# Low-rank path moved past layer 0: adapter product weighed by the layer-0 matrix and accumulated straight into the output bank, with the matching buffers, semaphores and engine schedules reworked

A Trainium2 kernel in raw Bass, reviewed for correctness before it was run.

## The reference

~~~python
import numpy as np
import jax
import jax.numpy as jnp
def _softmax(x, axis=-1):
    return jax.nn.softmax(x, axis=axis)
def _gelu(x):
    return jax.nn.gelu(x, approximate=True)
def _silu(x):
    return jax.nn.silu(x)
def _sigmoid(x):
    return jax.nn.sigmoid(x)
def _layernorm(x, axis=-1, eps=1e-05):
    m = jnp.mean(x, axis=axis, keepdims=True)
    v = jnp.var(x, axis=axis, keepdims=True)
    return (x - m) / jnp.sqrt(v + eps)
def _scatter_add(tgt, idx, src, axis=0):
    return tgt.at[idx].add(src)
def _segment_sum(src, seg, n):
    return jax.ops.segment_sum(src, seg, n)
kernel_name = 'mk_cond_resid_d2_seqx_r4_1a746b'
def setup_inputs(seed: int=0):
    np.random.seed(seed)
    _w = jnp.asarray
    def _rec_inputs():
        import jax
        import jax.numpy as jnp
        _rk = jax.random.key(seed)
        x = -7.109e-05 + 0.9999 * jax.random.normal(jax.random.fold_in(_rk, 1), (32, 64, 512), jnp.float32)
        _lenS = 64 - jax.random.randint(jax.random.fold_in(_rk, 7), (32,), 0, max(1, 64 // 4) + 1, jnp.int32)
        _lenS2 = 64 - jax.random.randint(jax.random.fold_in(_rk, 8), (32,), 0, max(1, 64 // 4) + 1, jnp.int32)
        itok_B_1_198 = jax.random.randint(jax.random.fold_in(_rk, 11), (32,), 1, 199, jnp.int32)
        itok_B_0_6 = jax.random.randint(jax.random.fold_in(_rk, 12), (32,), 0, 7, jnp.int32)
        return (x, itok_B_1_198, itok_B_0_6)
    x, itok_B_1_198, itok_B_0_6 = _rec_inputs()
    def _L0_cond_setup():
        import jax, jax.numpy as jnp
        import numpy as np
        B, C, T = (128, 64, 512)
        S, D = (200, 64)
        key = jax.random.key(seed)
        k1, k2, k3 = jax.random.split(key, 3)
        x = jax.random.normal(k1, (B, C, T), dtype=jnp.float32)
        conditions = jax.random.randint(k2, (B,), 0, S, dtype=jnp.int64)
        weights = jax.random.normal(k3, (S, C, D), dtype=jnp.float32) / jnp.sqrt(jnp.float32(C))
        return {'x': x, 'conditions': conditions, 'weights': weights}
    _L0_cond_all = _L0_cond_setup()
    _L0_cond_in = {k: v for k, v in _L0_cond_all.items() if k in ('weights',)}
    del _L0_cond_all
    def _L1_cond_setup():
        import jax, jax.numpy as jnp
        import numpy as np
        B, T, D_IN, D_OUT = (16, 512, 512, 512)
        N_ADAPTERS, RANK = (8, 16)
        key = jax.random.key(seed)
        k_x, k_w, k_a, k_b, k_s, k_idx = jax.random.split(key, 6)
        x = jax.random.normal(k_x, (B, T, D_IN), dtype=jnp.float32)
        W = jax.random.normal(k_w, (D_OUT, D_IN), dtype=jnp.float32) * (1.0 / np.sqrt(D_IN))
        A = jax.random.normal(k_a, (N_ADAPTERS, RANK, D_IN), dtype=jnp.float32) * 0.02
        Bm = jax.random.normal(k_b, (N_ADAPTERS, D_OUT, RANK), dtype=jnp.float32) * 0.02
        scalings = jnp.ones((N_ADAPTERS,), dtype=jnp.float32)
        adapter_idx = jax.random.randint(k_idx, (B,), 0, N_ADAPTERS, dtype=jnp.int32)
        return {'x': x, 'W': W, 'A': A, 'Bm': Bm, 'scalings': scalings, 'adapter_idx': adapter_idx}
    _L1_cond_all = _L1_cond_setup()
    _L1_cond_in = {k: v for k, v in _L1_cond_all.items() if k in ('W', 'A', 'Bm', 'scalings')}
    del _L1_cond_all
    return {'x': x, 'itok_B_1_198': itok_B_1_198, 'itok_B_0_6': itok_B_0_6, 'L0_cond_weights': _L0_cond_in['weights'], 'L1_cond_W': _L1_cond_in['W'], 'L1_cond_A': _L1_cond_in['A'], 'L1_cond_Bm': _L1_cond_in['Bm'], 'L1_cond_scalings': _L1_cond_in['scalings']}
def reference(x, itok_B_1_198, itok_B_0_6, L0_cond_weights, L1_cond_W, L1_cond_A, L1_cond_Bm, L1_cond_scalings):
    import jax
    import jax.numpy as jnp
    def _L0_cond_ref(x, conditions, weights):
        import jax, jax.numpy as jnp
        import numpy as np
        B, C, T = (128, 64, 512)
        S, D = (200, 64)
        w = weights[conditions]
        return jnp.einsum('bct,bcd->bdt', x, w)
    def _L1_cond_ref(x, W, A, Bm, scalings, adapter_idx):
        import jax, jax.numpy as jnp
        import numpy as np
        B, T, D_IN, D_OUT = (16, 512, 512, 512)
        N_ADAPTERS, RANK = (8, 16)
        H = jnp.einsum('btd,od->bto', x, W)
        A_b = A[adapter_idx]
        B_b = Bm[adapter_idx]
        s_b = scalings[adapter_idx]
        xa = jnp.einsum('btd,brd->btr', x, A_b)
        delta = jnp.einsum('btr,bor->bto', xa, B_b)
        delta = jax.lax.stop_gradient(delta * s_b[:, None, None])
        return H + delta
    x = x + _L0_cond_ref(x, itok_B_1_198, L0_cond_weights)
    x = x + _L1_cond_ref(x, L1_cond_W, L1_cond_A, L1_cond_Bm, L1_cond_scalings, itok_B_0_6)
    return x
_drawn_inputs = setup_inputs
def setup_inputs(seed=0):
    import zlib
    import numpy as np
    out = dict(_drawn_inputs(seed))
    spreads = {'L1_cond_scalings': (1.0, 0.2)}
    factors = {}
    for name, (base, spread) in spreads.items():
        noise = np.random.default_rng([zlib.crc32(name.encode()), seed]).standard_normal(out[name].shape)
        drawn = base * np.exp(spread * noise) if base else spread * noise
        out[name] = jnp.asarray(drawn.astype(out[name].dtype))
    for name, factor in factors.items():
        out[name] = (out[name] * factor).astype(out[name].dtype)
    return out
~~~

## The kernel before

This version passed the check below.

~~~python
from contextlib import ExitStack
import concourse.bass as bass
from concourse import mybir
def adapted_residual_kernel(nc, xt, indices, w0, w_t, a_t, b_t, scales, out):
    fp32 = mybir.dt.float32
    fp32r = mybir.dt.float32r
    int32 = mybir.dt.int32
    ALU = mybir.AluOpType
    ACT = mybir.ActivationFunctionType
    ds = bass.ds
    TILES, P, WIDTH = xt.shape
    C = w0.shape[1]
    PER = P // C
    K = WIDTH // P
    ADAPTERS, RANK, OUT = b_t.shape
    AC = PER * RANK
    ROW = AC + OUT + AC
    HALF = (OUT + AC) // 2
    BANK = 512
    GROUPS = 4
    XBUFS = 3
    BBUFS = 4
    WARM_UP = 9
    READ = 2
    AHEAD = 6
    FIRST = (AC, 0)
    A_BANK = (1, 0)
    A_AT = BANK - HALF
    Z_PARTS = (((BANK - HALF, 0, HALF), (0, HALF, OUT - HALF)),
               ((BANK - HALF + AC, 0, HALF - AC), (0, HALF - AC, HALF)))
    BANK_AT = (BANK - HALF, 0)
    HH, HL, LH = 0, 1, 2
    PRODUCTS = [(n, k) for n in (HH, LH, HL) for k in range(K)]
    BATCHES = ((0, 1), (1, 2)) + tuple((t, t + 2) for t in range(2, TILES, 2))
    BATCH_OF = [next(i for i, (a, b) in enumerate(BATCHES) if a <= t < b) for t in range(TILES)]
    ctx = ExitStack()
    with ctx:
        def sb(name, shape, dt):
            return ctx.enter_context(nc.sbuf_tensor(name, shape, dt))
        def ps(name, shape):
            return ctx.enter_context(nc.psum_tensor(name, shape, fp32))
        def sem(name):
            return ctx.enter_context(nc.semaphore(name))
        index_sb = sb("index_sb", [1, 2, TILES * PER], int32)
        ident = sb("ident", [P, P], fp32)
        ident_r = sb("ident_r", [P, P], fp32r)
        own_rank = sb("own_rank", [P, AC], fp32)
        low_rows = sb("low_rows", [P, 1], fp32)
        scale_sb = sb("scale_sb", [P, ADAPTERS], fp32)
        warm = sb("warm", [1, 2], fp32)
        w_raw = sb("w_raw", [P, K, OUT], fp32)
        moving = sb("moving", [P, 2, K, ROW], fp32r)
        a_raw = sb("a_raw", [P, ADAPTERS, K * RANK], fp32)
        a_scaled = sb("a_scaled", [P, ADAPTERS, K * RANK], fp32)
        a_table = sb("a_table", [P, ADAPTERS, 2, K * RANK], fp32r)
        b_raw = sb("b_raw", [P, BBUFS, OUT], fp32)
        b_high = sb("b_high", [P, 2, OUT], fp32r)
        b_stack = sb("b_stack", [P, 2, OUT], fp32r)
        x_raw = sb("x_raw", [P, TILES, WIDTH], fp32)
        x_high = sb("x_high", [P, XBUFS, WIDTH], fp32r)
        x_low = sb("x_low", [P, XBUFS, WIDTH], fp32r)
        w0_sb = sb("w0_sb", [P, TILES, P], fp32)
        w0_high = sb("w0_high", [P, TILES, P], fp32r)
        w0_low = sb("w0_low", [P, TILES, P], fp32r)
        low_rank = sb("low_rank", [P, AC], fp32)
        low_rank_parts = sb("low_rank_parts", [P, PER, 2, 2, RANK], fp32r)
        low_rank_t = sb("low_rank_t", [P, 2, P], fp32r)
        z_high = sb("z_high", [P, 2, OUT], fp32r)
        z_low = sb("z_low", [P, 2, OUT], fp32r)
        out_sb = sb("out_sb", [P, TILES, OUT], fp32)
        z_ps = [ps(f"z_ps{i}", [P, 2, BANK]) for i in range(2)]
        out_ps = [ps(f"out_ps{i}", [P, OUT]) for i in range(2)]
        turned_ps = [ps(f"turned_ps{i}", [P, BANK]) for i in range(2)]
        index_loaded = sem("index_loaded")
        x_loaded = [sem(f"x_loaded{t}") for t in range(TILES)]
        w_loaded = [sem(f"w_loaded{k}") for k in range(K)]
        a_loaded = sem("a_loaded")
        scales_loaded = sem("scales_loaded")
        b_loaded = [sem(f"b_loaded{i}") for i in range(BBUFS)]
        w0_loaded = [sem(f"w0_loaded{i}") for i in range(len(BATCHES))]
        ident_step = sem("ident_step")
        ident_ready = sem("ident_ready")
        ident_r_ready = sem("ident_r_ready")
        own_rank_ready = sem("own_rank_ready")
        warm_ready = sem("warm_ready")
        w0_cleared = sem("w0_cleared")
        w_diag = sem("w_diag")
        w_high_ready = sem("w_high_ready")
        w_low_ready = sem("w_low_ready")
        a_scaled_ready = sem("a_scaled_ready")
        a_high_ready = sem("a_high_ready")
        a_ready = sem("a_ready")
        a_cols_ready = sem("a_cols_ready")
        b_high_ready = sem("b_high_ready")
        low_rows_ready = sem("low_rows_ready")
        b_stack_ready = sem("b_stack_ready")
        x_high_ready = sem("x_high_ready")
        x_low_ready = sem("x_low_ready")
        w0_added = sem("w0_added")
        w0_high_ready = sem("w0_high_ready")
        w0_low_ready = sem("w0_low_ready")
        low_rank_done = sem("low_rank_done")
        low_rank_masked = sem("low_rank_masked")
        parts_high_ready = sem("parts_high_ready")
        parts_ready = sem("parts_ready")
        turned = sem("turned")
        low_rank_ready = sem("low_rank_ready")
        z_done = sem("z_done")
        z_high_ready = sem("z_high_ready")
        z_low_ready = sem("z_low_ready")
        out_done = sem("out_done")
        out_ready = sem("out_ready")
        last_ready = sem("last_ready")
        stored = sem("stored")
        block = ctx.enter_context(nc.Block())
        def read_indices(eng, kind, t, count, tiles):
            _, values = nc.values_load_multi_w_load_instructions(
                index_sb[0:1, kind, PER * t:PER * (t + tiles)], engines=(eng.engine,), min_val=0, max_val=count - 1)
            return [values[PER * i:PER * (i + 1)] for i in range(tiles)]
        def z_part(t, bank):
            at, col, n = Z_PARTS[t % 2][bank]
            return z_ps[t % 2][:, bank, at:at + n], col, n
        @block.sync
        def _(sync):
            def load_x(t):
                sync.dma_start(x_raw[:, t, :], xt[t]).then_inc(x_loaded[t], 16)
            def load_w(k):
                sync.dma_start(w_raw[:, k, :], w_t[k * P:(k + 1) * P, :]).then_inc(w_loaded[k], 16)
            def load_w0(which, t):
                for s in range(PER):
                    sync.dma_start(w0_sb[s * C:(s + 1) * C, t, s * C:(s + 1) * C],
                                   w0[ds(which[s], 1), :, :].rearrange("a c d -> (a c) d"),
                                   ).then_inc(w0_loaded[BATCH_OF[t]], 16)
            def store(t):
                sync.wait_ge(out_ready, t + 1)
                sync.dma_start(out[PER * t:PER * (t + 1), :, :].rearrange("s c l -> (s c) l"),
                               out_sb[:, t, :]).then_inc(stored, 16)
            sync.dma_start(index_sb[:], indices.rearrange("(a i) n -> a i n", a=1)).then_inc(index_loaded, 16)
            load_x(0)
            load_w(2)
            load_w(3)
            sync.wait_ge(index_loaded, 16)
            which = read_indices(sync, 0, 0, w0.shape[0], READ)
            sync.wait_ge(w0_cleared, 1)
            load_w0(which[0], 0)
            load_x(1)
            load_w0(which[1], 1)
            load_x(2)
            which = read_indices(sync, 0, 2, w0.shape[0], READ)
            load_w0(which[0], 2)
            load_w0(which[1], 3)
            load_x(3)
            for t in range(4, TILES):
                if t % READ == 0:
                    which = read_indices(sync, 0, t, w0.shape[0], READ)
                load_x(t)
                load_w0(which[t % READ], t)
                if t >= AHEAD:
                    store(t - AHEAD)
            for t in range(TILES - AHEAD, TILES - 1):
                store(t)
            last = TILES - 1
            sync.wait_ge(last_ready, 1)
            sync.dma_start(out[PER * last:, :, OUT // 2:].rearrange("s c l -> (s c) l"),
                           out_sb[:, last, OUT // 2:]).then_inc(stored, 16)
        @block.gpsimd
        def _(pool):
            nc.gpsimd.memset(ident[:], 0.0).then_inc(ident_step, 1)
            pool.wait_ge(ident_step, 1)
            nc.gpsimd.affine_select(out=ident[:], in_=ident[:], compare_op=ALU.not_equal, fill=1.0,
                                    base=0, pattern=[[-1, P]], channel_multiplier=1).then_inc(ident_ready, 1)
            def add_diagonal(k):
                pool.wait_ge(w_loaded[k], 16)
                diag = w_raw[:, k, k * P:(k + 1) * P]
                nc.gpsimd.tensor_tensor(out=diag, in0=diag, in1=ident[:], op=ALU.add).then_inc(w_diag, 1)
            def take_a(which, t):
                at = 0 if t % 2 else AC + OUT
                if t >= 2:
                    pool.wait_ge(low_rank_done, t - 1)
                for s in range(PER):
                    dst = moving[:, :, :, at + s * RANK:at + (s + 1) * RANK].rearrange("p h k r -> p (h k) r")
                    src = a_table[:, ds(which[s], 1), :, :].rearrange("p a h (k r) -> p (a h k) r", k=K)
                    nc.gpsimd.tensor_copy(dst, src.bitcast(fp32)).then_inc(a_cols_ready, 1)
            def load_b(which, t):
                if t >= BBUFS:
                    pool.wait_ge(b_stack_ready, t - BBUFS + 1)
                for s in range(PER):
                    pool.dma_start(b_raw[s * C:(s + 1) * C, t % BBUFS, :],
                                   b_t[ds(which[s], 1), :, :].to_broadcast([GROUPS, RANK, OUT]),
                                   ).then_inc(b_loaded[t % BBUFS], 16)
            def add_identity(i):
                first, end = BATCHES[i]
                pool.wait_ge(w0_loaded[i], 16 * PER * (end - first))
                every = ident[:].rearrange("p (a q) -> p a q", a=1).to_broadcast([P, end - first, P])
                nc.gpsimd.tensor_tensor(out=w0_sb[:, first:end, :], in0=w0_sb[:, first:end, :], in1=every,
                                        op=ALU.add).then_inc(w0_added, 1)
            pool.wait_ge(ident_ready, 1)
            pool.wait_ge(index_loaded, 16)
            which = read_indices(pool, 1, 0, ADAPTERS, READ)
            for k in range(K):
                add_diagonal(k)
            load_b(which[0], 0)
            pool.wait_ge(a_ready, 1)
            take_a(which[0], 0)
            load_b(which[1], 1)
            add_identity(0)
            take_a(which[1], 1)
            add_identity(1)
            for t in range(2, TILES):
                if t % READ == 0:
                    which = read_indices(pool, 1, t, ADAPTERS, READ)
                load_b(which[t % READ], t)
                take_a(which[t % READ], t)
                if t % 2:
                    add_identity(BATCH_OF[t])
        @block.scalar
        def _(act):
            def load_w(k):
                act.dma_start(w_raw[:, k, :], w_t[k * P:(k + 1) * P, :]).then_inc(w_loaded[k], 16)
            load_w(0)
            load_w(1)
            act.dma_start(a_raw[:], a_t).then_inc(a_loaded, 16)
            act.dma_start(scale_sb[:], scales.rearrange("(a n) -> a n", a=1).to_broadcast([P, ADAPTERS]),
                          ).then_inc(scales_loaded, 16)
            act.wait_ge(warm_ready, 1)
            nc.scalar.activation(warm[0:1, 1:2], warm[0:1, 0:1], ACT.Copy)
            def high_of_w(k):
                act.wait_ge(w_diag, k + 1)
                nc.scalar.activation(moving[:, 0, k, AC:AC + OUT], w_raw[:, k, :], ACT.Copy).then_inc(w_high_ready, 1)
            def high_of_z(t):
                for bank in range(2):
                    z, col, n = z_part(t, bank)
                    act.wait_ge(z_done, 2 * t + bank + 1)
                    if bank == 0 and t >= 2:
                        act.wait_ge(out_done, t - 1)
                    nc.scalar.activation(z_high[:, t % 2, col:col + n], z, ACT.Copy).then_inc(z_high_ready, 1)
            def high_of_b(t):
                act.wait_ge(b_loaded[t % BBUFS], 16 * PER * (t // BBUFS + 1))
                if t >= 2:
                    act.wait_ge(b_stack_ready, t - 1)
                nc.scalar.activation(b_high[:, t % 2, :], b_raw[:, t % BBUFS, :], ACT.Copy,
                                     scale=low_rows[:, 0:1]).then_inc(b_high_ready, 1)
            def high_of_x(t):
                act.wait_ge(x_loaded[t], 16)
                if t >= XBUFS:
                    act.wait_ge(z_done, 2 * (t - XBUFS) + 1)
                nc.scalar.activation(x_high[:, t % XBUFS, :], x_raw[:, t, :], ACT.Copy).then_inc(x_high_ready, 1)
            def take_turned(t):
                act.wait_ge(turned, t + 1)
                nc.scalar.activation(low_rank_t[:, t % 2, :], turned_ps[t % 2][:, 0:P],
                                     ACT.Copy).then_inc(low_rank_ready, 1)
            def take_out(t):
                act.wait_ge(out_done, t + 1)
                nc.scalar.activation(out_sb[:, t, :], out_ps[t % 2][:], ACT.Copy).then_inc(out_ready, 1)
            high_of_w(0)
            high_of_w(1)
            high_of_w(2)
            high_of_w(3)
            act.wait_ge(a_scaled_ready, 1)
            nc.scalar.activation(a_table[:, :, 0, :], a_scaled[:], ACT.Copy).then_inc(a_high_ready, 1)
            act.wait_ge(low_rows_ready, 1 + PER)
            high_of_b(0)
            take_turned(0)
            high_of_x(2)
            high_of_z(0)
            high_of_b(1)
            take_turned(1)
            high_of_x(3)
            for t in range(2, TILES):
                high_of_z(t - 1)
                if t == 2:
                    take_out(0)
                high_of_b(t)
                if t + 2 < TILES:
                    high_of_x(t + 2)
                take_turned(t)
                take_out(t - 1)
            last = TILES - 1
            high_of_z(last)
            act.wait_ge(out_done, last + 1)
            nc.scalar.activation(out_sb[:, last, 0:OUT // 2], out_ps[last % 2][:, 0:OUT // 2],
                                 ACT.Copy).then_inc(out_ready, 1)
            act.wait_ge(out_ready, TILES)
            act.dma_start(out[PER * last:, :, 0:OUT // 2].rearrange("s c l -> (s c) l"),
                          out_sb[:, last, 0:OUT // 2]).then_inc(stored, 16)
            act.wait_ge(stored, 16 * (TILES + 1))
        @block.vector
        def _(dve):
            nc.vector.memset(w0_sb[:], 0.0).then_inc(w0_cleared, 1)
            nc.vector.memset(warm[:], 0.0).then_inc(warm_ready, 1)
            nc.vector.memset(own_rank[:], 0.0).then_inc(own_rank_ready, 1)
            nc.vector.memset(low_rows[:], 0.0).then_inc(low_rows_ready, 1)
            dve.wait_ge(own_rank_ready, 1)
            for s in range(PER):
                nc.vector.memset(own_rank[s * C:(s + 1) * C, s * RANK:(s + 1) * RANK], 1.0).then_inc(own_rank_ready, 1)
            dve.wait_ge(low_rows_ready, 1)
            for s in range(PER):
                nc.vector.memset(low_rows[s * C + C // 2:(s + 1) * C, :], 1.0).then_inc(low_rows_ready, 1)
            dve.wait_ge(ident_ready, 1)
            nc.vector.tensor_copy(ident_r[:], ident[:]).then_inc(ident_r_ready, 1)
            def high_of_x(t):
                dve.wait_ge(x_loaded[t], 16)
                if t >= XBUFS:
                    dve.wait_ge(z_done, 2 * (t - XBUFS) + 1)
                nc.vector.tensor_copy(x_high[:, t % XBUFS, :], x_raw[:, t, :]).then_inc(x_high_ready, 1)
            def low_of_x(t):
                dve.wait_ge(x_high_ready, t + 1)
                nc.vector.tensor_tensor(out=x_low[:, t % XBUFS, :], in0=x_raw[:, t, :],
                                        in1=x_high[:, t % XBUFS, :].bitcast(fp32),
                                        op=ALU.subtract).then_inc(x_low_ready, 1)
            def low_of_w(k):
                dve.wait_ge(w_high_ready, k + 1)
                nc.vector.tensor_tensor(out=moving[:, 1, k, AC:AC + OUT], in0=w_raw[:, k, :],
                                        in1=moving[:, 0, k, AC:AC + OUT].bitcast(fp32),
                                        op=ALU.subtract).then_inc(w_low_ready, 1)
            def split_w0(i):
                first, end = BATCHES[i]
                dve.wait_ge(w0_added, i + 1)
                nc.vector.tensor_copy(w0_high[:, first:end, :], w0_sb[:, first:end, :]).then_inc(w0_high_ready, 1)
                dve.wait_ge(w0_high_ready, i + 1)
                nc.vector.tensor_tensor(out=w0_low[:, first:end, :], in0=w0_sb[:, first:end, :],
                                        in1=w0_high[:, first:end, :].bitcast(fp32),
                                        op=ALU.subtract).then_inc(w0_low_ready, 1)
            def low_of_z(t):
                for bank in range(2):
                    z, col, n = z_part(t, bank)
                    dve.wait_ge(z_high_ready, 2 * t + bank + 1)
                    if bank == 0 and t >= 2:
                        dve.wait_ge(out_done, t - 1)
                    nc.vector.tensor_tensor(out=z_low[:, t % 2, col:col + n], in0=z,
                                            in1=z_high[:, t % 2, col:col + n].bitcast(fp32),
                                            op=ALU.subtract).then_inc(z_low_ready, 1)
            def low_of_b(t):
                dve.wait_ge(b_high_ready, t + 1)
                if t >= 2:
                    dve.wait_ge(z_done, 2 * (t - 1))
                nc.vector.tensor_tensor(out=b_stack[:, t % 2, :], in0=b_raw[:, t % BBUFS, :],
                                        in1=b_high[:, t % 2, :].bitcast(fp32),
                                        op=ALU.subtract).then_inc(b_stack_ready, 1)
            def split_low_rank(t):
                dve.wait_ge(low_rank_done, t + 1)
                nc.vector.tensor_tensor(out=low_rank[:], in0=z_ps[t % 2][:, A_BANK[t % 2], A_AT:A_AT + AC],
                                        in1=own_rank[:], op=ALU.mult).then_inc(low_rank_masked, 1)
                if t:
                    dve.wait_ge(turned, t)
                dve.wait_ge(low_rank_masked, t + 1)
                twice = low_rank[:].rearrange("p (s h r) -> p s h r", s=PER, h=1).to_broadcast([P, PER, 2, RANK])
                nc.vector.tensor_copy(low_rank_parts[:, :, :, 0, :], twice).then_inc(parts_high_ready, 1)
                dve.wait_ge(parts_high_ready, t + 1)
                nc.vector.tensor_tensor(out=low_rank_parts[:, :, :, 1, :], in0=twice,
                                        in1=low_rank_parts[:, :, :, 0, :].bitcast(fp32),
                                        op=ALU.subtract).then_inc(parts_ready, 1)
            high_of_x(0)
            low_of_x(0)
            low_of_w(0)
            low_of_w(1)
            dve.wait_ge(a_loaded, 16)
            dve.wait_ge(scales_loaded, 16)
            every = scale_sb[:].rearrange("p (a q) -> p a q", q=1).to_broadcast([P, ADAPTERS, K * RANK])
            nc.vector.tensor_tensor(out=a_scaled[:], in0=a_raw[:], in1=every, op=ALU.mult).then_inc(a_scaled_ready, 1)
            low_of_w(2)
            low_of_w(3)
            dve.wait_ge(a_high_ready, 1)
            nc.vector.tensor_tensor(out=a_table[:, :, 1, :], in0=a_scaled[:],
                                    in1=a_table[:, :, 0, :].bitcast(fp32),
                                    op=ALU.subtract).then_inc(a_ready, 1)
            high_of_x(1)
            low_of_x(1)
            split_w0(0)
            dve.wait_ge(own_rank_ready, 1 + PER)
            split_low_rank(0)
            low_of_b(0)
            low_of_x(2)
            split_w0(1)
            split_low_rank(1)
            low_of_z(0)
            low_of_b(1)
            low_of_x(3)
            for t in range(2, TILES):
                low_of_z(t - 1)
                split_low_rank(t)
                low_of_b(t)
                if t + 2 < TILES:
                    low_of_x(t + 2)
                if t % 2 == 0:
                    split_w0(BATCH_OF[t])
            last = TILES - 1
            low_of_z(last)
            dve.wait_ge(out_ready, TILES)
            nc.vector.tensor_copy(out_sb[:, last, OUT // 2:], out_ps[last % 2][:, OUT // 2:]).then_inc(last_ready, 1)
        @block.tensor
        def _(pe):
            def products(t, bank, which):
                at = FIRST[t % 2] + bank * HALF
                for n, k in which:
                    x = x_low if n == LH else x_high
                    if (n, k) == (HH, 0):
                        pe.wait_ge(x_high_ready, t + 1)
                    if (n, k) == (LH, 0):
                        pe.wait_ge(x_low_ready, t + 1)
                    if t == 0:
                        pe.wait_ge(w_low_ready if n == HL else w_high_ready, k + 1)
                    last = nc.tensor.matmul(z_ps[t % 2][:, bank, BANK_AT[bank]:BANK_AT[bank] + HALF],
                                            x[:, t % XBUFS, k * P:(k + 1) * P],
                                            moving[:, int(n == HL), k, at:at + HALF],
                                            start=((n, k) == PRODUCTS[0]), stop=((n, k) == PRODUCTS[-1]))
                return last
            def low_rank_bank(t):
                pe.wait_ge(a_cols_ready, PER * (t + 1))
                if t >= 2:
                    pe.wait_ge(z_low_ready, 2 * (t - 1))
                products(t, A_BANK[t % 2], PRODUCTS).then_inc(low_rank_done, 1)
            def turn(t):
                if t == 0:
                    pe.wait_ge(ident_r_ready, 1)
                pe.wait_ge(parts_ready, t + 1)
                if t >= 2:
                    pe.wait_ge(low_rank_ready, t - 1)
                nc.tensor.matmul(turned_ps[t % 2][:, 0:P], low_rank_parts[:].rearrange("p s q h r -> p (s q h r)"),
                                 ident_r[:], start=True, stop=True).then_inc(turned, 1)
            def delta(t):
                pe.wait_ge(low_rank_ready, t + 1)
                pe.wait_ge(b_stack_ready, t + 1)
                for bank in range(2):
                    z, col, n = z_part(t, bank)
                    nc.tensor.matmul(z, low_rank_t[:, t % 2, :], b_stack[:, t % 2, col:col + n],
                                     start=False, stop=True, skip_group_check=True).then_inc(z_done, 1)
            def layer0(t):
                pe.wait_ge(z_high_ready, 2 * (t + 1))
                pe.wait_ge(w0_high_ready, BATCH_OF[t] + 1)
                pe.wait_ge(w0_low_ready, BATCH_OF[t] + 1)
                if t >= 2:
                    pe.wait_ge(out_ready, t - 1)
                nc.tensor.matmul(out_ps[t % 2][:], w0_high[:, t, :], z_high[:, t % 2, :], start=True, stop=False)
                nc.tensor.matmul(out_ps[t % 2][:], w0_low[:, t, :], z_high[:, t % 2, :], start=False, stop=False)
                pe.wait_ge(z_low_ready, 2 * (t + 1))
                nc.tensor.matmul(out_ps[t % 2][:], w0_high[:, t, :], z_low[:, t % 2, :],
                                 start=False, stop=True).then_inc(out_done, 1)
            pe.wait_ge(ident_ready, 1)
            for _ in range(WARM_UP):
                nc.tensor.matmul(turned_ps[1][:, 0:P], ident[:], ident[:], start=True, stop=True)
            products(0, 1 - A_BANK[0], PRODUCTS[0:2 * K])
            pe.wait_ge(a_cols_ready, PER)
            products(0, A_BANK[0], PRODUCTS).then_inc(low_rank_done, 1)
            products(0, 1 - A_BANK[0], PRODUCTS[2 * K:])
            pe.wait_ge(a_cols_ready, PER * 2)
            products(1, A_BANK[1], PRODUCTS[0:K])
            turn(0)
            products(1, A_BANK[1], PRODUCTS[K:]).then_inc(low_rank_done, 1)
            products(1, 1 - A_BANK[1], PRODUCTS[0:2 * K])
            turn(1)
            delta(0)
            products(1, 1 - A_BANK[1], PRODUCTS[2 * K:])
            delta(1)
            layer0(0)
            for t in range(2, TILES):
                low_rank_bank(t)
                products(t, 1 - A_BANK[t % 2], PRODUCTS[0:2 * K])
                turn(t)
                layer0(t - 1)
                products(t, 1 - A_BANK[t % 2], PRODUCTS[2 * K:])
                delta(t)
            layer0(TILES - 1)
def kernel(x, itok_B_1_198, itok_B_0_6, L0_cond_weights, L1_cond_W, L1_cond_A, L1_cond_Bm, L1_cond_scalings):
    import numpy as np
    import concourse.bacc as bacc
    from concourse import mybir as mb
    from concourse.bass_utils import run_bass_kernel_spmd
    n_adapters, rank, d_in = L1_cond_A.shape
    samples, c, _ = x.shape
    P = 128
    K = d_in // P
    per = P // c
    arrays = {
        "xt": np.asarray(x).reshape(samples // per, P, K, P).transpose(0, 3, 2, 1).reshape(samples // per, P, d_in),
        "indices": np.stack([np.asarray(itok_B_1_198), np.asarray(itok_B_0_6)]),
        "w0": np.asarray(L0_cond_weights),
        "w_t": np.asarray(L1_cond_W).T,
        "a_t": np.asarray(L1_cond_A).reshape(n_adapters, rank, K, P).transpose(3, 0, 2, 1).reshape(P, n_adapters, K * rank),
        "b_t": np.asarray(L1_cond_Bm).transpose(0, 2, 1),
        "scales": np.asarray(L1_cond_scalings),
    }
    arrays = {name: np.ascontiguousarray(a) for name, a in arrays.items()}
    out_shape = np.asarray(x).shape
    nc = bacc.Bacc("TRN2", target_bir_lowering=False, num_devices=1)
    args = [nc.dram_tensor(name, a.shape, mb.dt.from_np(a.dtype), kind="ExternalInput").ap()
            for name, a in arrays.items()]
    args.append(nc.dram_tensor("out", out_shape, mb.dt.float32, kind="ExternalOutput").ap())
    adapted_residual_kernel(nc, *args)
    result = run_bass_kernel_spmd(nc, [arrays], core_ids=[0])
    return result.results[0]["out"]
~~~

## The change

The old kernel transposed the masked low-rank product on TensorE and added its delta into the z banks before z could be split. The new one uses linearity: it multiplies the masked, group-replicated low-rank product by `w0_sb` in fp32, which gives a result that is already transposed. That result is split into high and low groups and accumulated against `b_stack` inside `layer0`. Each z bank can then be split as soon as its own products finish, so the z semaphores are kept per part (A bank and W bank) and the engine orders are rearranged to match.

~~~diff
--- before.py
+++ after.py
@@ -42,11 +42,11 @@
         def sem(name):
             return ctx.enter_context(nc.semaphore(name))
         index_sb = sb("index_sb", [1, 2, TILES * PER], int32)
         ident = sb("ident", [P, P], fp32)
-        ident_r = sb("ident_r", [P, P], fp32r)
-        own_rank = sb("own_rank", [P, AC], fp32)
+        own_rank = sb("own_rank", [P, PER, GROUPS, RANK], fp32)
         low_rows = sb("low_rows", [P, 1], fp32)
+        low_groups = sb("low_groups", [P, 1], fp32)
         scale_sb = sb("scale_sb", [P, ADAPTERS], fp32)
         warm = sb("warm", [1, 2], fp32)
         w_raw = sb("w_raw", [P, K, OUT], fp32)
         moving = sb("moving", [P, 2, K, ROW], fp32r)
@@ -61,17 +61,17 @@
         x_low = sb("x_low", [P, XBUFS, WIDTH], fp32r)
         w0_sb = sb("w0_sb", [P, TILES, P], fp32)
         w0_high = sb("w0_high", [P, TILES, P], fp32r)
         w0_low = sb("w0_low", [P, TILES, P], fp32r)
-        low_rank = sb("low_rank", [P, AC], fp32)
-        low_rank_parts = sb("low_rank_parts", [P, PER, 2, 2, RANK], fp32r)
-        low_rank_t = sb("low_rank_t", [P, 2, P], fp32r)
+        low_rank = sb("low_rank", [P, 2, PER, GROUPS, RANK], fp32)
+        v_high = sb("v_high", [P, 2, P], fp32r)
+        v_stack = sb("v_stack", [P, 2, P], fp32r)
         z_high = sb("z_high", [P, 2, OUT], fp32r)
         z_low = sb("z_low", [P, 2, OUT], fp32r)
         out_sb = sb("out_sb", [P, TILES, OUT], fp32)
         z_ps = [ps(f"z_ps{i}", [P, 2, BANK]) for i in range(2)]
         out_ps = [ps(f"out_ps{i}", [P, OUT]) for i in range(2)]
-        turned_ps = [ps(f"turned_ps{i}", [P, BANK]) for i in range(2)]
+        v_ps = [ps(f"v_ps{i}", [P, BANK]) for i in range(2)]
         index_loaded = sem("index_loaded")
         x_loaded = [sem(f"x_loaded{t}") for t in range(TILES)]
         w_loaded = [sem(f"w_loaded{k}") for k in range(K)]
         a_loaded = sem("a_loaded")
@@ -79,9 +79,8 @@
         b_loaded = [sem(f"b_loaded{i}") for i in range(BBUFS)]
         w0_loaded = [sem(f"w0_loaded{i}") for i in range(len(BATCHES))]
         ident_step = sem("ident_step")
         ident_ready = sem("ident_ready")
-        ident_r_ready = sem("ident_r_ready")
         own_rank_ready = sem("own_rank_ready")
         warm_ready = sem("warm_ready")
         w0_cleared = sem("w0_cleared")
         w_diag = sem("w_diag")
@@ -92,33 +91,38 @@
         a_ready = sem("a_ready")
         a_cols_ready = sem("a_cols_ready")
         b_high_ready = sem("b_high_ready")
         low_rows_ready = sem("low_rows_ready")
+        low_groups_ready = sem("low_groups_ready")
         b_stack_ready = sem("b_stack_ready")
         x_high_ready = sem("x_high_ready")
         x_low_ready = sem("x_low_ready")
         w0_added = sem("w0_added")
         w0_high_ready = sem("w0_high_ready")
         w0_low_ready = sem("w0_low_ready")
-        low_rank_done = sem("low_rank_done")
-        low_rank_masked = sem("low_rank_masked")
-        parts_high_ready = sem("parts_high_ready")
-        parts_ready = sem("parts_ready")
-        turned = sem("turned")
+        a_bank_done = sem("a_bank_done")
+        w_bank_done = sem("w_bank_done")
         low_rank_ready = sem("low_rank_ready")
-        z_done = sem("z_done")
-        z_high_ready = sem("z_high_ready")
-        z_low_ready = sem("z_low_ready")
+        v_done = sem("v_done")
+        v_high_ready = sem("v_high_ready")
+        v_ready = sem("v_ready")
+        z_high_ready = [sem("z_high_a_ready"), sem("z_high_w_ready")]
+        z_low_ready = [sem("z_low_a_ready"), sem("z_low_w_ready")]
         out_done = sem("out_done")
         out_ready = sem("out_ready")
         last_ready = sem("last_ready")
         stored = sem("stored")
+        A_PART, W_PART = 0, 1
+        bank_done = [a_bank_done, w_bank_done]
         block = ctx.enter_context(nc.Block())
         def read_indices(eng, kind, t, count, tiles):
             _, values = nc.values_load_multi_w_load_instructions(
                 index_sb[0:1, kind, PER * t:PER * (t + tiles)], engines=(eng.engine,), min_val=0, max_val=count - 1)
             return [values[PER * i:PER * (i + 1)] for i in range(tiles)]
-        def z_part(t, bank):
+        def bank_of(t, part):
+            return A_BANK[t % 2] if part == A_PART else 1 - A_BANK[t % 2]
+        def z_part(t, part):
+            bank = bank_of(t, part)
             at, col, n = Z_PARTS[t % 2][bank]
             return z_ps[t % 2][:, bank, at:at + n], col, n
         @block.sync
         def _(sync):
@@ -175,9 +179,9 @@
                 nc.gpsimd.tensor_tensor(out=diag, in0=diag, in1=ident[:], op=ALU.add).then_inc(w_diag, 1)
             def take_a(which, t):
                 at = 0 if t % 2 else AC + OUT
                 if t >= 2:
-                    pool.wait_ge(low_rank_done, t - 1)
+                    pool.wait_ge(a_bank_done, t - 1)
                 for s in range(PER):
                     dst = moving[:, :, :, at + s * RANK:at + (s + 1) * RANK].rearrange("p h k r -> p (h k) r")
                     src = a_table[:, ds(which[s], 1), :, :].rearrange("p a h (k r) -> p (a h k) r", k=K)
                     nc.gpsimd.tensor_copy(dst, src.bitcast(fp32)).then_inc(a_cols_ready, 1)
@@ -226,15 +230,16 @@
             nc.scalar.activation(warm[0:1, 1:2], warm[0:1, 0:1], ACT.Copy)
             def high_of_w(k):
                 act.wait_ge(w_diag, k + 1)
                 nc.scalar.activation(moving[:, 0, k, AC:AC + OUT], w_raw[:, k, :], ACT.Copy).then_inc(w_high_ready, 1)
-            def high_of_z(t):
-                for bank in range(2):
-                    z, col, n = z_part(t, bank)
-                    act.wait_ge(z_done, 2 * t + bank + 1)
-                    if bank == 0 and t >= 2:
-                        act.wait_ge(out_done, t - 1)
-                    nc.scalar.activation(z_high[:, t % 2, col:col + n], z, ACT.Copy).then_inc(z_high_ready, 1)
+            def high_of_z(t, part):
+                z, col, n = z_part(t, part)
+                act.wait_ge(bank_done[part], t + 1)
+                if part == A_PART:
+                    act.wait_ge(low_rank_ready, t + 1)
+                if t >= 2:
+                    act.wait_ge(out_done, t - 1)
+                nc.scalar.activation(z_high[:, t % 2, col:col + n], z, ACT.Copy).then_inc(z_high_ready[part], 1)
             def high_of_b(t):
                 act.wait_ge(b_loaded[t % BBUFS], 16 * PER * (t // BBUFS + 1))
                 if t >= 2:
                     act.wait_ge(b_stack_ready, t - 1)
@@ -242,14 +247,16 @@
                                      scale=low_rows[:, 0:1]).then_inc(b_high_ready, 1)
             def high_of_x(t):
                 act.wait_ge(x_loaded[t], 16)
                 if t >= XBUFS:
-                    act.wait_ge(z_done, 2 * (t - XBUFS) + 1)
+                    act.wait_ge(w_bank_done, t - XBUFS + 1)
                 nc.scalar.activation(x_high[:, t % XBUFS, :], x_raw[:, t, :], ACT.Copy).then_inc(x_high_ready, 1)
-            def take_turned(t):
-                act.wait_ge(turned, t + 1)
-                nc.scalar.activation(low_rank_t[:, t % 2, :], turned_ps[t % 2][:, 0:P],
-                                     ACT.Copy).then_inc(low_rank_ready, 1)
+            def high_of_v(t):
+                act.wait_ge(v_done, t + 1)
+                if t >= 2:
+                    act.wait_ge(v_ready, t - 1)
+                nc.scalar.activation(v_high[:, t % 2, :], v_ps[t % 2][:, 0:P], ACT.Copy,
+                                     scale=low_groups[:, 0:1]).then_inc(v_high_ready, 1)
             def take_out(t):
                 act.wait_ge(out_done, t + 1)
                 nc.scalar.activation(out_sb[:, t, :], out_ps[t % 2][:], ACT.Copy).then_inc(out_ready, 1)
             high_of_w(0)
@@ -258,26 +265,30 @@
             high_of_w(3)
             act.wait_ge(a_scaled_ready, 1)
             nc.scalar.activation(a_table[:, :, 0, :], a_scaled[:], ACT.Copy).then_inc(a_high_ready, 1)
             act.wait_ge(low_rows_ready, 1 + PER)
+            high_of_z(0, A_PART)
             high_of_b(0)
-            take_turned(0)
+            high_of_z(0, W_PART)
+            act.wait_ge(low_groups_ready, 1)
             high_of_x(2)
-            high_of_z(0)
+            high_of_v(0)
+            high_of_z(1, A_PART)
             high_of_b(1)
-            take_turned(1)
             high_of_x(3)
+            high_of_v(1)
+            last = TILES - 1
             for t in range(2, TILES):
-                high_of_z(t - 1)
-                if t == 2:
-                    take_out(0)
+                high_of_z(t - 1, W_PART)
                 high_of_b(t)
                 if t + 2 < TILES:
                     high_of_x(t + 2)
-                take_turned(t)
+                high_of_z(t, A_PART)
+                high_of_v(t)
+                if t == 2:
+                    take_out(0)
                 take_out(t - 1)
-            last = TILES - 1
-            high_of_z(last)
+            high_of_z(last, W_PART)
             act.wait_ge(out_done, last + 1)
             nc.scalar.activation(out_sb[:, last, 0:OUT // 2], out_ps[last % 2][:, 0:OUT // 2],
                                  ACT.Copy).then_inc(out_ready, 1)
             act.wait_ge(out_ready, TILES)
@@ -291,18 +302,20 @@
             nc.vector.memset(own_rank[:], 0.0).then_inc(own_rank_ready, 1)
             nc.vector.memset(low_rows[:], 0.0).then_inc(low_rows_ready, 1)
             dve.wait_ge(own_rank_ready, 1)
             for s in range(PER):
-                nc.vector.memset(own_rank[s * C:(s + 1) * C, s * RANK:(s + 1) * RANK], 1.0).then_inc(own_rank_ready, 1)
+                nc.vector.memset(own_rank[s * C:(s + 1) * C, s, :, :], 1.0).then_inc(own_rank_ready, 1)
             dve.wait_ge(low_rows_ready, 1)
             for s in range(PER):
                 nc.vector.memset(low_rows[s * C + C // 2:(s + 1) * C, :], 1.0).then_inc(low_rows_ready, 1)
             dve.wait_ge(ident_ready, 1)
-            nc.vector.tensor_copy(ident_r[:], ident[:]).then_inc(ident_r_ready, 1)
+            odd_groups = ident[:].rearrange("p (a q r) -> p q a r", q=2, r=RANK)[:, 1, :, :]
+            nc.vector.tensor_reduce(out=low_groups[:], in_=odd_groups, axis=mybir.AxisListType.XY,
+                                    op=ALU.add).then_inc(low_groups_ready, 1)
             def high_of_x(t):
                 dve.wait_ge(x_loaded[t], 16)
                 if t >= XBUFS:
-                    dve.wait_ge(z_done, 2 * (t - XBUFS) + 1)
+                    dve.wait_ge(w_bank_done, t - XBUFS + 1)
                 nc.vector.tensor_copy(x_high[:, t % XBUFS, :], x_raw[:, t, :]).then_inc(x_high_ready, 1)
             def low_of_x(t):
                 dve.wait_ge(x_high_ready, t + 1)
                 nc.vector.tensor_tensor(out=x_low[:, t % XBUFS, :], in0=x_raw[:, t, :],
@@ -320,37 +333,38 @@
                 dve.wait_ge(w0_high_ready, i + 1)
                 nc.vector.tensor_tensor(out=w0_low[:, first:end, :], in0=w0_sb[:, first:end, :],
                                         in1=w0_high[:, first:end, :].bitcast(fp32),
                                         op=ALU.subtract).then_inc(w0_low_ready, 1)
-            def low_of_z(t):
-                for bank in range(2):
-                    z, col, n = z_part(t, bank)
-                    dve.wait_ge(z_high_ready, 2 * t + bank + 1)
-                    if bank == 0 and t >= 2:
-                        dve.wait_ge(out_done, t - 1)
-                    nc.vector.tensor_tensor(out=z_low[:, t % 2, col:col + n], in0=z,
-                                            in1=z_high[:, t % 2, col:col + n].bitcast(fp32),
-                                            op=ALU.subtract).then_inc(z_low_ready, 1)
+            def low_of_z(t, part):
+                z, col, n = z_part(t, part)
+                dve.wait_ge(z_high_ready[part], t + 1)
+                if t >= 2:
+                    dve.wait_ge(out_done, t - 1)
+                nc.vector.tensor_tensor(out=z_low[:, t % 2, col:col + n], in0=z,
+                                        in1=z_high[:, t % 2, col:col + n].bitcast(fp32),
+                                        op=ALU.subtract).then_inc(z_low_ready[part], 1)
             def low_of_b(t):
                 dve.wait_ge(b_high_ready, t + 1)
                 if t >= 2:
-                    dve.wait_ge(z_done, 2 * (t - 1))
+                    dve.wait_ge(out_done, t - 1)
                 nc.vector.tensor_tensor(out=b_stack[:, t % 2, :], in0=b_raw[:, t % BBUFS, :],
                                         in1=b_high[:, t % 2, :].bitcast(fp32),
                                         op=ALU.subtract).then_inc(b_stack_ready, 1)
-            def split_low_rank(t):
-                dve.wait_ge(low_rank_done, t + 1)
-                nc.vector.tensor_tensor(out=low_rank[:], in0=z_ps[t % 2][:, A_BANK[t % 2], A_AT:A_AT + AC],
-                                        in1=own_rank[:], op=ALU.mult).then_inc(low_rank_masked, 1)
-                if t:
-                    dve.wait_ge(turned, t)
-                dve.wait_ge(low_rank_masked, t + 1)
-                twice = low_rank[:].rearrange("p (s h r) -> p s h r", s=PER, h=1).to_broadcast([P, PER, 2, RANK])
-                nc.vector.tensor_copy(low_rank_parts[:, :, :, 0, :], twice).then_inc(parts_high_ready, 1)
-                dve.wait_ge(parts_high_ready, t + 1)
-                nc.vector.tensor_tensor(out=low_rank_parts[:, :, :, 1, :], in0=twice,
-                                        in1=low_rank_parts[:, :, :, 0, :].bitcast(fp32),
-                                        op=ALU.subtract).then_inc(parts_ready, 1)
+            def take_low_rank(t):
+                dve.wait_ge(a_bank_done, t + 1)
+                if t >= 2:
+                    dve.wait_ge(v_done, t - 1)
+                u = z_ps[t % 2][:, A_BANK[t % 2], A_AT:A_AT + AC]
+                each = u.rearrange("p (s g r) -> p s g r", s=PER, g=1).to_broadcast([P, PER, GROUPS, RANK])
+                nc.vector.tensor_tensor(out=low_rank[:, t % 2], in0=each, in1=own_rank[:],
+                                        op=ALU.mult).then_inc(low_rank_ready, 1)
+            def low_of_v(t):
+                dve.wait_ge(v_high_ready, t + 1)
+                if t >= 2:
+                    dve.wait_ge(out_done, t - 1)
+                nc.vector.tensor_tensor(out=v_stack[:, t % 2, :], in0=v_ps[t % 2][:, 0:P],
+                                        in1=v_high[:, t % 2, :].bitcast(fp32),
+                                        op=ALU.subtract).then_inc(v_ready, 1)
             high_of_x(0)
             low_of_x(0)
             low_of_w(0)
             low_of_w(1)
@@ -367,31 +381,38 @@
             high_of_x(1)
             low_of_x(1)
             split_w0(0)
             dve.wait_ge(own_rank_ready, 1 + PER)
-            split_low_rank(0)
+            take_low_rank(0)
+            low_of_z(0, A_PART)
             low_of_b(0)
+            low_of_z(0, W_PART)
+            split_w0(1)
             low_of_x(2)
-            split_w0(1)
-            split_low_rank(1)
-            low_of_z(0)
+            low_of_v(0)
+            take_low_rank(1)
+            low_of_z(1, A_PART)
             low_of_b(1)
             low_of_x(3)
+            low_of_v(1)
+            last = TILES - 1
             for t in range(2, TILES):
-                low_of_z(t - 1)
-                split_low_rank(t)
+                low_of_z(t - 1, W_PART)
                 low_of_b(t)
+                take_low_rank(t)
+                low_of_z(t, A_PART)
                 if t + 2 < TILES:
                     low_of_x(t + 2)
+                low_of_v(t)
                 if t % 2 == 0:
                     split_w0(BATCH_OF[t])
-            last = TILES - 1
-            low_of_z(last)
+            low_of_z(last, W_PART)
             dve.wait_ge(out_ready, TILES)
             nc.vector.tensor_copy(out_sb[:, last, OUT // 2:], out_ps[last % 2][:, OUT // 2:]).then_inc(last_ready, 1)
         @block.tensor
         def _(pe):
-            def products(t, bank, which):
+            def products(t, part, which):
+                bank = bank_of(t, part)
                 at = FIRST[t % 2] + bank * HALF
                 for n, k in which:
                     x = x_low if n == LH else x_high
                     if (n, k) == (HH, 0):
@@ -404,63 +425,59 @@
                                             x[:, t % XBUFS, k * P:(k + 1) * P],
                                             moving[:, int(n == HL), k, at:at + HALF],
                                             start=((n, k) == PRODUCTS[0]), stop=((n, k) == PRODUCTS[-1]))
                 return last
-            def low_rank_bank(t):
+            def a_bank(t):
                 pe.wait_ge(a_cols_ready, PER * (t + 1))
                 if t >= 2:
-                    pe.wait_ge(z_low_ready, 2 * (t - 1))
-                products(t, A_BANK[t % 2], PRODUCTS).then_inc(low_rank_done, 1)
-            def turn(t):
-                if t == 0:
-                    pe.wait_ge(ident_r_ready, 1)
-                pe.wait_ge(parts_ready, t + 1)
-                if t >= 2:
-                    pe.wait_ge(low_rank_ready, t - 1)
-                nc.tensor.matmul(turned_ps[t % 2][:, 0:P], low_rank_parts[:].rearrange("p s q h r -> p (s q h r)"),
-                                 ident_r[:], start=True, stop=True).then_inc(turned, 1)
-            def delta(t):
+                    pe.wait_ge(z_low_ready[A_PART], t - 1)
+                products(t, A_PART, PRODUCTS).then_inc(a_bank_done, 1)
+            def w_bank(t, first, end):
+                if first == 0 and t >= 2:
+                    pe.wait_ge(z_low_ready[W_PART], t - 1)
+                last = products(t, W_PART, PRODUCTS[first:end])
+                if end == len(PRODUCTS):
+                    last.then_inc(w_bank_done, 1)
+            def weigh_low_rank(t):
                 pe.wait_ge(low_rank_ready, t + 1)
-                pe.wait_ge(b_stack_ready, t + 1)
-                for bank in range(2):
-                    z, col, n = z_part(t, bank)
-                    nc.tensor.matmul(z, low_rank_t[:, t % 2, :], b_stack[:, t % 2, col:col + n],
-                                     start=False, stop=True, skip_group_check=True).then_inc(z_done, 1)
+                pe.wait_ge(w0_added, BATCH_OF[t] + 1)
+                if t >= 2:
+                    pe.wait_ge(v_ready, t - 1)
+                nc.tensor.matmul(v_ps[t % 2][:, 0:P], low_rank[:, t % 2].rearrange("p s g r -> p (s g r)"),
+                                 w0_sb[:, t, :], start=True, stop=True).then_inc(v_done, 1)
             def layer0(t):
-                pe.wait_ge(z_high_ready, 2 * (t + 1))
-                pe.wait_ge(w0_high_ready, BATCH_OF[t] + 1)
                 pe.wait_ge(w0_low_ready, BATCH_OF[t] + 1)
+                pe.wait_ge(z_high_ready[A_PART], t + 1)
+                pe.wait_ge(z_high_ready[W_PART], t + 1)
                 if t >= 2:
                     pe.wait_ge(out_ready, t - 1)
                 nc.tensor.matmul(out_ps[t % 2][:], w0_high[:, t, :], z_high[:, t % 2, :], start=True, stop=False)
                 nc.tensor.matmul(out_ps[t % 2][:], w0_low[:, t, :], z_high[:, t % 2, :], start=False, stop=False)
-                pe.wait_ge(z_low_ready, 2 * (t + 1))
+                pe.wait_ge(v_ready, t + 1)
+                pe.wait_ge(b_stack_ready, t + 1)
+                nc.tensor.matmul(out_ps[t % 2][:], v_stack[:, t % 2, :], b_stack[:, t % 2, :], start=False, stop=False)
+                pe.wait_ge(z_low_ready[A_PART], t + 1)
+                pe.wait_ge(z_low_ready[W_PART], t + 1)
                 nc.tensor.matmul(out_ps[t % 2][:], w0_high[:, t, :], z_low[:, t % 2, :],
                                  start=False, stop=True).then_inc(out_done, 1)
             pe.wait_ge(ident_ready, 1)
             for _ in range(WARM_UP):
-                nc.tensor.matmul(turned_ps[1][:, 0:P], ident[:], ident[:], start=True, stop=True)
-            products(0, 1 - A_BANK[0], PRODUCTS[0:2 * K])
-            pe.wait_ge(a_cols_ready, PER)
-            products(0, A_BANK[0], PRODUCTS).then_inc(low_rank_done, 1)
-            products(0, 1 - A_BANK[0], PRODUCTS[2 * K:])
-            pe.wait_ge(a_cols_ready, PER * 2)
-            products(1, A_BANK[1], PRODUCTS[0:K])
-            turn(0)
-            products(1, A_BANK[1], PRODUCTS[K:]).then_inc(low_rank_done, 1)
-            products(1, 1 - A_BANK[1], PRODUCTS[0:2 * K])
-            turn(1)
-            delta(0)
-            products(1, 1 - A_BANK[1], PRODUCTS[2 * K:])
-            delta(1)
+                nc.tensor.matmul(v_ps[1][:, 0:P], ident[:], ident[:], start=True, stop=True)
+            w_bank(0, 0, 2 * K)
+            a_bank(0)
+            w_bank(0, 2 * K, 3 * K)
+            a_bank(1)
+            weigh_low_rank(0)
+            w_bank(1, 0, 2 * K)
+            weigh_low_rank(1)
+            w_bank(1, 2 * K, 3 * K)
             layer0(0)
             for t in range(2, TILES):
-                low_rank_bank(t)
-                products(t, 1 - A_BANK[t % 2], PRODUCTS[0:2 * K])
-                turn(t)
+                a_bank(t)
+                w_bank(t, 0, 2 * K)
+                weigh_low_rank(t)
                 layer0(t - 1)
-                products(t, 1 - A_BANK[t % 2], PRODUCTS[2 * K:])
-                delta(t)
+                w_bank(t, 2 * K, 3 * K)
             layer0(TILES - 1)
 def kernel(x, itok_B_1_198, itok_B_0_6, L0_cond_weights, L1_cond_W, L1_cond_A, L1_cond_Bm, L1_cond_scalings):
     import numpy as np
     import concourse.bacc as bacc
~~~

## The check

The check is the build for the chip, then a run in the instruction-level simulator with its race detector on. The run must end, and the outputs must be finite and agree with the reference within bounds. The ways it can end:

A. it passes
B. a data race: two accesses to the same memory (SBUF, PSUM or DRAM) that nothing orders, a PSUM bank conflict among them
C. a semaphore race: a wait that different increments can meet, or an increment or clear that is not ordered with a wait and can change what the wait sees
D. deadlock or hang: instructions wait on each other for ever, whether the build finds the cycle, the simulator stops, or the run times out
E. NaN or inf turns up in an output or on the way
F. wrong values: finite, but they differ from the reference by more than the check allows
G. a read of memory that was never written or still holds another tile's data, or an access out of bounds
H. the build refuses the kernel: no space, an operand or instruction that the hardware rules do not allow, or a check of the builder such as low-precision accumulation
I. the chip stops the program with an error

## The review, before the run

Numbers: TILES 16, PER 2, C 64, K 4, RANK 16, GROUPS 4, AC 32, HALF 272, nine w0 batches.

**Algebra and layout.** The result is (I+w0)ᵀ·z + (I+w0)ᵀ·u·B.
- `weigh_low_rank` computes `low_rank`ᵀ·`w0_sb`, shape [(s g r), d]. The `own_rank` mask and the block-diagonal `w0_sb` keep the samples apart.
- Row s·64+g·16+r matches `b_raw`, which is filled as [GROUPS, RANK] per sample.
- `low_groups` sums the identity over columns a·32+16+r, so it is 1 exactly on groups 1 and 3.
- `low_rows` marks groups 2 and 3. The four groups therefore give hi·hi, lo·hi, hi·lo and lo·lo.
- Even and odd tiles both put u at 240:272 of the A bank. `Z_PARTS` is now indexed through `bank_of`, and the columns add to 512 (240+272).

**z banks.**
- DVE reads u, then ACT reads the A bank after `act.wait_ge(low_rank_ready, t + 1)`, then DVE reads it again after `z_high_ready[part]`. ACT and DVE therefore never share the bank at once.
- PE rewrites each bank only after `z_low_ready[...]` reaches t-1, which is tile t-2 of the same parity and bank.
- The W bank follows the same chain from `w_bank_done`.

**v_ps, v_high, v_stack, low_rank.**
- `v_ps` is rewritten after `v_ready` t-1, and ACT then DVE are ordered by `v_high_ready`.
- `low_rank` waits for `v_done` t-1, `v_high` for `v_ready` t-1, and `v_stack` for `out_done` t-1.
- The warm-up matmuls write `v_ps[1]`, which nothing reads before `weigh_low_rank(1)` restarts it.

**b_stack, z_high, z_low.** All are now last read in `layer0`, and every reuse waits for `out_done` t-1. `b_stack` was moved to that wait with its reader.

**w0_sb.** PE is a new reader and waits for `w0_added`. No write to those tiles follows. Dropping `w0_high_ready` in `layer0` is safe because `split_w0` waits for it before the instruction that raises `w0_low_ready`.

**x slots.** `w_bank_done >= t-2` follows all 24 products of tile t-3, including the LH ones that waited for `x_low_ready`. Both `x_high` and `x_low` are covered.

**moving.** `take_a` waits for `a_bank_done` t-1. The W-bank windows (32:304 and 272:544) never touch the adapter columns.

**Semaphore with two producers.** `x_high_ready` deserves the least trust. DVE raises it for tiles 0 and 1, ACT from tile 2, and ACT's `high_of_x(2)` no longer follows a wait on the transpose. It does follow `high_of_z(0, A_PART)`, which waits for `low_rank_ready >= 1`. DVE raises that after `low_of_x(1)`, which itself waits for `x_high_ready >= 2`. The increments stay totally ordered.

**Deadlock.**
- At start, `take_low_rank(0)` needs only `a_bank(0)` and batch 0, and `weigh_low_rank(0)` follows `a_bank(1)`. ACT issues `high_of_x(2)` before `high_of_v(0)`, which matches DVE's order.
- For even t, `weigh_low_rank(t)` needs Pool's trip t+1. That trip waits for `a_bank_done >= t` and `b_stack_ready >= t-2`, both earlier on PE and DVE.
- `layer0(t-1)` needs `out_ready >= t-2`, raised by `take_out(t-3)` one ACT trip or more before. `take_out(0)` sits in trip 2, before `layer0(2)` needs it.
- `low_of_z(t-1, W_PART)` leads DVE's trip t, before `layer0(t-1)` waits for it.
- `out_ready` totals 16 and `stored` totals 17·16, both as awaited.

**Build rules.**
- PSUM is 4+2+2 = 8 banks, and SBUF grows by under 2 KiB from about 161 KiB.
- `take_low_rank` uses three free dimensions with a zero step, the shape the old `twice` used, and has one PSUM input.
- The `weigh_low_rank` operands are both fp32, and all `layer0` operands are fp32r written as fp32r.
- The XY `tensor_reduce` from [P, 4, 16] to [P, 1] is the only new instruction form and looks legal.

**Uninitialised data and numerics.** Every new buffer is fully written before it is read. The fp32 product with a high/low split should be no less precise than before.

Chances: A 88%, B 3%, C 2%, D 2%, E 0.5%, F 2%, G 0.5%, H 1.5%, I 0.5%.

Forecast: A

## The result

The version passed the check. It also gave the right result on a Trainium2 chip.

## Why

The version passed the simulator check and gave the right result on a Trainium2 chip. What follows is read from the code. Every altered variant named below was not run.

**Two producers of one semaphore.** `x_high_ready` is raised by DVE for tiles 0 and 1 and by ACT from tile 2.
- On DVE, `low_of_x(1)` waits for `x_high_ready` to reach 2 and stands before `take_low_rank(0)`, which raises `low_rank_ready` to 1.
- On ACT, `high_of_z(0, A_PART)` stands before `high_of_x(2)` and contains `act.wait_ge(low_rank_ready, t + 1)`. ACT's first increment therefore comes after both of DVE's.
- Without that line, the waits left in front of `high_of_x(2)` need no more than tile 0's x. ACT's increment could then have met DVE's wait for 2.

**The A bank.** Three readings follow each other: DVE takes u in `take_low_rank`, ACT copies the bank, and DVE subtracts. The same `low_rank_ready` wait separates the first two, and `dve.wait_ge(z_high_ready[part], t + 1)` separates the last two. Without the first wait, ACT and DVE could have read one bank together. PE rewrites a bank only after `z_low_ready` of that part reaches t - 1, which is tile t - 2, the previous tile of that parity.

**`b_stack` after its reader moved.** The matmul that reads it is now in `layer0`, and `low_of_b` waits with `dve.wait_ge(out_done, t - 1)`, which means `layer0(t-2)` has finished. In PE's order, the last products of tile t - 2 come before `layer0(t-2)`. A wait on `w_bank_done` at t - 1 in the old place would have let DVE overwrite a slot still to be read at tile 2, because `w_bank(1, 2 * K, 3 * K)` precedes `layer0(0)` on PE. From tile 3 on, `low_of_z(t - 1, W_PART)`, which stands ahead of `low_of_b(t)`, already follows `layer0(t-2)`.

**x slots.** Reuse for tile t waits for `w_bank_done` at t - 2, so for tile t - 3. The last four products of the W bank are the HL ones, which read `x_high`, and they come after `a_bank` of the same tile. A wait on `a_bank_done` would not cover them by itself, though ACT's earlier `high_of_z(t - 3, W_PART)` already makes the same wait on `w_bank_done`.

**Group order.** Rows of v are s·64 + g·16 + r.
- `low_groups` is 1 on odd g, so the groups of `v_stack` are hi, lo, hi, lo.
- `low_rows` is 1 on the upper half of each sample, so the groups of `b_stack` are hi, hi, lo, lo.
- Together the four groups give all four products once. Had both masks marked the same groups, two of the products would have been doubled and two lost.

**The product itself.** `w0_sb` is zero outside the samples' diagonal blocks and already holds the identity. `weigh_low_rank` waits for `w0_added`, so v is uᵀ(I + w0), the transpose of (I + w0)ᵀu. Reading before that increment could have lost the residual's share.

**The open group in `out_ps`.** Between `start=True` and `stop=True`, PE waits for `v_ready`, `b_stack_ready` and `z_low_ready`. No other matmul is issued in between, so nothing clears the partial sum.

**Progress.** In each loop trip, ACT has `high_of_z(t - 1, W_PART)` before `take_out(t - 1)`, and PE has `weigh_low_rank(t)` before `layer0(t - 1)`. `layer0(t-1)` waits for that z part, and `take_out(t-1)` waits for `layer0(t-1)`. With the two ACT calls exchanged, ACT and PE would have waited on each other.

No run with a wait left out is shown, so the evidence does not settle which waits are needed in practice. It gives no error margin and no timing.

## On a chip

The check counts a PSUM bank conflict that nothing orders as a data race, and it reported none; for two engines on one PSUM bank and quadrant at once, the Trainium skill's page "PSUM — Partial Sum Buffer" says that the chip then reports an error and that colliding reads mostly return wrong data. For this version a chip run is reported with the right result, and the code orders the readers of each bank by semaphores. How many runs were made on the chip is not shown.

## The review in hindsight

The forecast was right. The deciding step was the trace of the place it trusted least: "It does follow `high_of_z(0, A_PART)`, which waits for `low_rank_ready >= 1`", carried back to `low_of_x(1)` and its wait for 2. That closed the semaphore with two producers by lines of code, after the old wait on the transpose had gone.

The other useful step was to follow each reader that moved: "`b_stack` was moved to that wait with its reader".

There are two gaps. The review did not trace the `out_ps` accumulation group, which stays open across more waits on DVE than before and has a new matmul inside it. It also wrote "Every new buffer is fully written before it is read" without quoting `act.wait_ge(low_groups_ready, 1)`, the line that covers `low_groups`. Neither gap changed the outcome.

## What to carry to other kernels

When a change moves the last reader of a buffer to a later instruction, find every wait that frees that buffer and check that it covers the new reader. When a wait disappears, look for other orderings it supplied, above all for a semaphore raised by two engines. When two engines read one PSUM bank, check that a semaphore separates even the reads, since the Trainium skill's page on PSUM counts read against read as a collision.
